# Start-up reordering in the one-level part: order of the first loads, timing of the S3 sums and stores, first splits, and the first extra matmuls of unit 1

A Trainium2 kernel in raw Bass, reviewed for correctness before it was run.

## The reference

~~~python
import numpy as np
import jax
import jax.numpy as jnp
def _softmax(x, axis=-1):
    return jax.nn.softmax(x, axis=axis)
def _gelu(x):
    return jax.nn.gelu(x, approximate=True)
def _silu(x):
    return jax.nn.silu(x)
def _sigmoid(x):
    return jax.nn.sigmoid(x)
def _layernorm(x, axis=-1, eps=1e-05):
    m = jnp.mean(x, axis=axis, keepdims=True)
    v = jnp.var(x, axis=axis, keepdims=True)
    return (x - m) / jnp.sqrt(v + eps)
def _scatter_add(tgt, idx, src, axis=0):
    return tgt.at[idx].add(src)
def _segment_sum(src, seg, n):
    return jax.ops.segment_sum(src, seg, n)
kernel_name = 'mk_cond_resid_d2_seqx_r2_b44e0b'
def setup_inputs(seed: int=0):
    np.random.seed(seed)
    _w = jnp.asarray
    def _rec_inputs():
        import jax
        import jax.numpy as jnp
        _rk = jax.random.key(seed)
        x = -0.000125 + 0.9999 * jax.random.normal(jax.random.fold_in(_rk, 1), (8, 512, 2048), jnp.float32)
        _lenS = 512 - jax.random.randint(jax.random.fold_in(_rk, 7), (8,), 0, max(1, 512 // 4) + 1, jnp.int32)
        _lenS2 = 512 - jax.random.randint(jax.random.fold_in(_rk, 8), (8,), 0, max(1, 512 // 4) + 1, jnp.int32)
        itok_B_3_7 = jax.random.randint(jax.random.fold_in(_rk, 11), (8,), 3, 8, jnp.int32)
        itok_B_0_15 = jax.random.randint(jax.random.fold_in(_rk, 12), (8,), 0, 16, jnp.int32)
        return (x, itok_B_3_7, itok_B_0_15)
    x, itok_B_3_7, itok_B_0_15 = _rec_inputs()
    def _L0_cond_setup():
        import jax, jax.numpy as jnp
        import numpy as np
        RANK = 16
        ALPHA = 16.0
        SCALING = ALPHA / RANK
        N_ADAPTERS = 8
        IN_F = 2048
        OUT_F = 2048
        BATCH = 4
        SEQ = 1024
        key = jax.random.key(seed)
        kx, ka, kb, ki = jax.random.split(key, 4)
        x = jax.random.normal(kx, (BATCH, SEQ, IN_F), dtype=jnp.float32)
        A = jax.random.normal(ka, (N_ADAPTERS, OUT_F, RANK), dtype=jnp.float32) * 0.02
        B = jax.random.normal(kb, (N_ADAPTERS, RANK, IN_F), dtype=jnp.float32) * 0.02
        adapter_ids = jax.random.randint(ki, (BATCH,), 0, N_ADAPTERS, dtype=jnp.int32)
        return {'x': x, 'A': A, 'B': B, 'adapter_ids': adapter_ids}
    _L0_cond_all = _L0_cond_setup()
    _L0_cond_in = {k: v for k, v in _L0_cond_all.items() if k in ('A', 'B')}
    del _L0_cond_all
    def _L1_cond_setup():
        import jax, jax.numpy as jnp
        import numpy as np
        SCALING = 16.0 / 16
        key = jax.random.key(seed)
        k1, k2, k3, k4, k5 = jax.random.split(key, 5)
        B, S, D_IN, D_OUT, R, N_ADPT = (8, 1024, 2048, 2048, 16, 16)
        x = jax.random.normal(k1, (B, S, D_IN), dtype=jnp.float32)
        adapter_indices = jax.random.randint(k2, (B,), 0, N_ADPT, dtype=jnp.int32)
        W = jax.random.normal(k3, (D_IN, D_OUT), dtype=jnp.float32) * 0.02
        lora_A = jax.random.normal(k4, (N_ADPT, D_IN, R), dtype=jnp.float32) * 0.02
        lora_B = jax.random.normal(k5, (N_ADPT, R, D_OUT), dtype=jnp.float32) * 0.02
        return {'x': x, 'adapter_indices': adapter_indices, 'W': W, 'lora_A': lora_A, 'lora_B': lora_B}
    _L1_cond_all = _L1_cond_setup()
    _L1_cond_in = {k: v for k, v in _L1_cond_all.items() if k in ('W', 'lora_A', 'lora_B')}
    del _L1_cond_all
    return {'x': x, 'itok_B_3_7': itok_B_3_7, 'itok_B_0_15': itok_B_0_15, 'L0_cond_A': _L0_cond_in['A'], 'L0_cond_B': _L0_cond_in['B'], 'L1_cond_W': _L1_cond_in['W'], 'L1_cond_lora_A': _L1_cond_in['lora_A'], 'L1_cond_lora_B': _L1_cond_in['lora_B']}
def reference(x, itok_B_3_7, itok_B_0_15, L0_cond_A, L0_cond_B, L1_cond_W, L1_cond_lora_A, L1_cond_lora_B):
    import jax
    import jax.numpy as jnp
    def _L0_cond_ref(x, A, B, adapter_ids):
        import jax, jax.numpy as jnp
        import numpy as np
        RANK = 16
        ALPHA = 16.0
        SCALING = ALPHA / RANK
        N_ADAPTERS = 8
        IN_F = 2048
        OUT_F = 2048
        BATCH = 4
        SEQ = 1024
        B_sel = B[adapter_ids]
        A_sel = A[adapter_ids]
        Bx = jnp.einsum('bni,bri->bnr', x, B_sel)
        out = jnp.einsum('bnr,bor->bno', Bx, A_sel)
        return out * SCALING
    def _L1_cond_ref(x, adapter_indices, W, lora_A, lora_B):
        import jax, jax.numpy as jnp
        import numpy as np
        SCALING = 16.0 / 16
        base_out = jnp.einsum('bsi,io->bso', x, W)
        A = lora_A[adapter_indices]
        Bm = lora_B[adapter_indices]
        xr = jnp.einsum('bsi,bir->bsr', x, A)
        lora_out = jnp.einsum('bsr,bro->bso', xr, Bm)
        return base_out + lora_out * SCALING
    x = x + _L0_cond_ref(x, L0_cond_A, L0_cond_B, itok_B_3_7)
    x = x + _L1_cond_ref(x, itok_B_0_15, L1_cond_W, L1_cond_lora_A, L1_cond_lora_B)
    return x
_drawn_inputs = setup_inputs
def setup_inputs(seed=0):
    import zlib
    import numpy as np
    out = dict(_drawn_inputs(seed))
    spreads = {}
    factors = {}
    for name, (base, spread) in spreads.items():
        noise = np.random.default_rng([zlib.crc32(name.encode()), seed]).standard_normal(out[name].shape)
        drawn = base * np.exp(spread * noise) if base else spread * noise
        out[name] = jnp.asarray(drawn.astype(out[name].dtype))
    for name, factor in factors.items():
        out[name] = (out[name] * factor).astype(out[name].dtype)
    return out
~~~

## The kernel before

This version passed the check below.

Parts that the change does not touch are left out, as marked.

~~~python
from contextlib import ExitStack
import concourse.bass as bass
from concourse import mybir
F32 = mybir.dt.float32
F32R = mybir.dt.float32r
I32 = mybir.dt.int32
ALU = mybir.AluOpType
P = 128
P1, P2, P6, P7, P4, P3, P5 = range(7)
PRODUCTS, UNITS = 7, 8
X11, X12, X21, X22 = range(4)
S2, S3, F3, F5 = range(4)
A11, A12, A21, A22 = range(4)
P_PRODUCTS = (P1, P2, P7, P4)
M1, M2, M6, M7, M4, M3, M5 = range(7)
Q1, Q2, Q6, Q5, Q7, Q3, Q4 = range(7)
Q_UNITS = 14
CHAIN = (Q1, Q6, Q7, Q4)
C11, C12, C21, C22 = range(4)
ADDS = {Q1: ((C11, True),), Q2: ((C11, False),), Q6: ((C12, True),), Q5: ((C12, False), (C22, True)),
        Q7: ((C22, False),), Q3: ((C12, False),), Q4: ((C21, True),)}
LAST_OF = {C11: Q2, C12: Q3, C22: Q7, C21: Q4}
W_QUARTER = {Q1: (0, 0), Q2: (0, 1), Q4: (1, 1)}
X_TILE = {Q1: 0, Q2: 1, Q6: 0, Q5: 0, Q7: 2, Q3: 3, Q4: 1}
X_QUARTER = (0, 2, 1, 3)
W_BLOCK = {M1: A11, M2: A12, M4: A22}
W_SUM = {M7: S3, M6: S2, M3: F3, M5: F5}
FIRST_OF = {P1: M1, P2: M2, P7: M7, P6: M6, P4: M4, P3: M3, P5: M5}
X_BLOCK = {M1: (0, 0), M2: (1, 0), M7: (0, 1), M6: (0, 0), M4: (1, 0), M3: (1, 1), M5: (1, 1)}
IN_OF = (M1, M2, M7, M3)
IN_Q = (Q1, Q2, Q7, Q3)
SLOT = {Q1: 0, Q2: 0, Q7: 1, Q3: 1}
GROUP = {M2: (0, 1, 0, 0), M7: (1, 0, 1, 1), M4: (0, 1, 0, 0), M5: (1, 0, 1, 1)}
FIN = {4: (C11, 0), 5: (C11, 1), 9: (C22, 0), 10: (C22, 1), 11: (C12, 0), 12: (C12, 1)}
# ... lines 35 to 38 left out
def one_level(nc, ctx, own, shared, xT, A0n, B0, W, A1, B1, yT):
    NB = shared.ids.shape[2]
    NA0, _, C, R = A0n.shape
    NA1 = B1.shape[0]
    N = xT.shape[5]
    D = C * P
    HC = C // 2
    HD = D // 2
    PAIRS = NB // 4
    LAST = PAIRS * PRODUCTS * UNITS
    BANKS, RAWS, STAGES = 5, 4, 4
# ... lines 50 to 68 left out
    FIRST = PRODUCTS * UNITS
# ... lines 70 to 107 left out
    def a0_due(n):
        if 0 <= n < 3:
            return [(0, 0), (0, 1)] if n == 0 else [(0, n + 1)]
        due = slot_due(n)
        if due and n >= 4 and due[0] in P_PRODUCTS[1:]:
            return [(P_PRODUCTS.index(due[0]), due[1])]
        return []
    def finds_p(n):
# ... lines 116 to 119 left out
    JOB_TILE = {js3: 0, js1: 4, js2: 6, js4: 2}
    JOB_WHEN = {(js3, 0): 4, (js3, 1): 5, (js1, 0): 5, (js2, 0): 6, (js1, 1): 6, (js2, 1): 7, (js4, 0): 8, (js4, 1): 8}
    LAST_READ = {js3: js2, js1: js1, js2: js4, js4: js4}
# ... lines 123 to 127 left out
    PLACES = RAWS + 3 + 4
# ... lines 129 to 151 left out
    def sb(name, shape, dt=F32):
        return own.enter_context(nc.sbuf_tensor(name, shape, dt))
    def sem(name):
        return ctx.enter_context(nc.semaphore(name))
# ... lines 156 to 161 left out
    x_raw = [None] * 4
    for i in (X12, X21, X22, X11):
        x_raw[i] = sb(f"x_raw{i}", [P, HC, N])
    u2 = sb("u2", [P, UNITS, N])
# ... lines 166 to 178 left out
    with ExitStack() as last:
        a0_hi, a0_lo = (last.enter_context(nc.sbuf_tensor(name, [P, HC, P], F32R)) for name in ("a0_hi", "a0_lo"))
        q1 = last.enter_context(nc.sbuf_tensor("q1", [P, 2, N], F32))
    with ExitStack() as last:
        w_more = [last.enter_context(nc.sbuf_tensor(f"w_more{i}", [P, 2, N], F32)) for i in range(3)]
    s2 = [u3[:, 4 + 2 * i:6 + 2 * i, :] for i in range(2)] + [lr_raw[:, :].rearrange("p (c n) -> p c n", c=2)]
    a0_raw = u3[:, 0:4, :].rearrange("p m n -> p (m n)").rearrange("p (b c r) -> p b c r", b=NB, c=C)
    a1_raw = u3[:, 4:8, :].rearrange("p m n -> p (m n)").rearrange("p (b c r) -> p b c r", b=NB, c=C)
    a0_late = lr_raw[:, :].rearrange("p (b c r) -> p b c r", b=NB, c=HC)
    ids_loaded = shared.ids_loaded
    x_loaded = [[sem(f"x_loaded{i}{j}") for j in range(4)] for i in range(4)]
# ... lines 190 to 197 left out
    u3_stored = [sem(f"u3_stored{g}") for g in range(2)]
    a0_loaded = sem("a0_loaded")
    a0_late_loaded = sem("a0_late_loaded")
    a1_loaded = sem("a1_loaded")
# ... lines 202 to 214 left out
    sum_begun = sem("sum_begun")
    postsum_done = sem("postsum_done")
    w_hi_done = sem("w_hi_done")
    w_ready = sem("w_ready")
# ... lines 219 to 273 left out
    def w_tile(n):
# ... lines 275 to 279 left out
        if n in place_of:
# ... lines 281 to 285 left out
            t = i - RAWS - 3
            return {IN_U3: u3, IN_X12: x_raw[X12], IN_X11: x_raw[X11]}[region_of[n]][:, 2 * t:2 * t + 2, :]
        return w_raw[n % RAWS]
    def w_came(n):
# ... lines 290 to 305 left out
    def sum_kept(kind, u):
        if kind == S3:
            return s3_stored[u % 4], 16 * (u // 4 + 1)
        if kind == S2:
# ... lines 310 to 313 left out
    def gpsimd(pool, early):
# ... lines 315 to 328 left out
        def load_lr(i):
            p, b, half, _ = lr_plan[i]
            if i == 0:
                pool.wait_ge(b1_copied, 16 * NB)
                pool.wait_ge(a0_ready, 4 * len(P_PRODUCTS))
            else:
# ... lines 335 to 379 left out
        pool.wait_ge(ids_loaded, 32)
        for b in range(NB):
            pool.dma_start(a0_raw[:, b, :, :], A0n[bass.ds(id0(b), 1), :, :, :].rearrange("a p c r -> (a p) c r")
                           ).then_inc(a0_loaded, 16)
        load_in(0)
        for b in range(NB):
            pool.dma_start(a1_raw[:, b, :, :], A1[bass.ds(id1(b), 1), :, :, :].rearrange("a p c r -> (a p) c r")
                           ).then_inc(a1_loaded, 16)
        for n in range(LAST + 1):
# ... lines 389 to 407 left out
            if n == unit(0, P7, 0):
                pool.wait_ge(w_ready, unit(0, P6, 5) + 1)
                pool.wait_ge(s2_stored[2], 16 * 2)
                for b in range(NB):
                    pool.dma_start(a0_late[:, b, :, :], A0n[bass.ds(id0(b), 1), :, HC:C, :]
                                   .rearrange("a p c r -> (a p) c r")).then_inc(a0_late_loaded, 16)
                for b in range(NB):
                    pool.dma_start(lrw[b, R:2 * R, :], B1[bass.ds(id1(b), 1), :, :].rearrange("a r n -> (a r) n")
                                   ).then_inc(b1_copied, 16)
# ... lines 417 to 430 left out
    def sync(sp, early):
        def load_x(p, i, j):
            if p and i == X21:
                sp.wait_ge(w_ready, unit(0, P5, 4 + j) + 1)
# ... lines 435 to 440 left out
            elif p:
                user = {X11: P5, X22: P3}[i]
                sp.wait_ge(x_ready, 4 * ((p - 1) * PRODUCTS + user) + j + 1)
            elif i in (X12, X22):
# ... lines 445 to 448 left out
        def raw_free(n):
            p, o, u = at(n)
            if o == P1:
                sp.wait_ge(postsum_done, u + 1)
            elif two_blocks(p, o):
                sp.wait_ge(presum_done, presums.index(n) + 1)
            else:
                sp.wait_ge(w_ready, n + 1)
        def load_raw(n):
            _, o, u = at(n)
            if n >= RAWS:
                raw_free(n - RAWS)
            if o == P7:
                sp.wait_ge(*sum_kept(S3, u))
                src = unit_of(w_sum[S3], u)
            else:
                src = unit_of(W[{P1: A11, P2: A12, P6: A22, P4: A22, P3: A12, P5: A21}[o]], u)
            sp.dma_start(w_raw[n % RAWS][:, :, :], src).then_inc(w_loaded[n % RAWS], 16)
        def store_sum(kind, u):
            if kind == S2:
                sp.dma_start(unit_of(w_sum[S2], u), s2[u % 3]).then_inc(s2_stored[u % 3], 16)
                return
            sp.dma_start(unit_of(w_sum[S3], u), s3_tile(u)).then_inc(s3_stored[u % 4], 16)
        def load_a21(u):
            sp.dma_start(s3_tile(u), unit_of(W[A21], u)).then_inc(x_loaded[X22 if u > 3 else X12][u % 4], 16)
        def store_kept(n):
# ... lines 475 to 478 left out
        def load_second(n):
            _, o, u = at(n)
            if o == P6:
                if u < 2:
                    sp.wait_ge(a1_ready, 2)
                elif u > 2:
                    sp.wait_ge(w_ready, n - 3 + 1)
                    sp.wait_ge(s2_stored[u % 3], 16 * (u // 3))
                sp.wait_ge(*sum_kept(S3, u))
                sp.dma_start(w_tile(n)[:, :, :], unit_of(w_sum[S3], u)).then_inc(s2_loaded[u % 3], 16)
                return
            use = keep_use(n)
# ... lines 491 to 523 left out
                sp.dma_start(lr_more[2 * R * c:2 * R * (c + 1), :], lrw[2 * p + b, :, HD:D]
                             ).then_inc(lr_more_loaded, 16)
        def load_weights(n):
            _, o, u = at(n)
            i, region = place_of[n], region_of[n]
            uses = place_uses[i]
            before = uses[uses.index(n) - 1] if uses.index(n) else None
            if before is not None and region_of[before] == region:
                for pair in place_free(before):
                    sp.wait_ge(*pair)
            elif i < RAWS:
                raw_free(FIRST - RAWS + i)
            elif region is None:
                sp.wait_ge(*unit_end(unit(0, P4, 7)))
                sp.wait_ge(p_added, 6)
            else:
                t = i - RAWS - 3
                sp.wait_ge(*{IN_U3: (u3_stored[t // 2], 64), IN_X12: (x_ready, 4 * (PRODUCTS + P7) + t + 1),
                             IN_X11: (x_ready, 4 * (PRODUCTS + P5) + t + 1)}[region])
            kind = {P6: S2, P7: S3, P3: F3, P5: F5}.get(o)
            if kind is None:
                src = unit_of(W[{P1: A11, P2: A12, P4: A22}[o]], u)
            else:
                sp.wait_ge(*sum_kept(kind, u))
                src = unit_of(w_sum[kind], u)
            sp.dma_start(w_tile(n)[:, :, :], src).then_inc(w_loaded[i], 16)
        def store_job(o, k, e):
            n = unit(1, o, JOB_TILE[k] + e)
            sp.wait_ge(job_summed, job_no[o, k, e])
            sp.dma_start(w_ops[FIRST_OF[o], k, :, 2 * e:2 * e + 2, :], w_tile(n)[:, :, :]
                           ).then_inc(job_stored[place_of[n]], 16)
        load_x(0, X11, 0)
        load_raw(0)
        load_x(0, X11, 1)
        load_raw(1)
        load_a21(0)
        load_x(0, X11, 2)
        load_raw(2)
        load_a21(1)
        load_x(0, X11, 3)
        load_raw(3)
        for n in range(-1, LAST + 1):
            p, o, u = at(n)
            if RAWS <= n + RAWS < FIRST:
                load_raw(n + RAWS)
            if n < 0 or p == 0:
                if 0 <= n + 3 < UNITS:
                    load_a21(n + 3)
                if o == P1 and 2 <= u < 6:
                    load_x(0, X21, u - 2)
                if o == P2 and u < 4:
                    load_x(0, X12, u)
                    load_x(0, X22, u)
            if 0 <= n < LAST and p + 1 < PAIRS:
                if (o, u) in ((P4, 1), (P4, 2), (P4, 3), (P4, 4)):
                    load_x(p + 1, X12, (2, 0, 3, 1)[u - 1])
                if o == P3 and 2 <= u < 6:
                    load_x(p + 1, X22, u - 2)
                if o == P5 and 1 <= u < 5:
                    load_x(p + 1, X11, u - 1)
            if 0 < p < PAIRS and o == P1 and u < 4:
                load_x(p, X21, u)
            if n + 1 < UNITS:
                sp.wait_ge(postsum_done, n + 2)
                store_sum(S3, n + 1)
            if unit(0, P6, 0) <= n + 1 < unit(0, P7, 0):
                sp.wait_ge(presum_done, presums.index(n + 1) + 1)
                store_sum(S2, at(n + 1)[2])
            if 0 <= n + 1 < LAST and keep_use(n + 1) is not None:
                store_kept(n + 1)
            for m in range(unit(0, P6, 0), unit(0, P7, 0)):
                if n == (unit(0, P2, 3 + at(m)[2]) if at(m)[2] < 3 else m - 2):
                    load_second(m)
            for m in range(unit(0, P3, 0), unit(1, P1, 0)):
                if n == (unit(0, P4, 2) + keep_use(m) if keep_use(m) < 4 else m - 4):
                    load_second(m)
            for s, (i, done) in enumerate(LATE_T2):
                if n == (LATE_T2[s - 1][1] + 1 if s and LATE_T2[s - 1][0] == i else done - 1):
                    for k in range(3):
                        load_late_t2(s, k)
            if n + 3 in place_of:
                load_weights(n + 3)
            if n in lr_load_at and lr_plan[lr_load_at[n]][1:3] == (1, 0):
                load_lr_more(lr_load_at[n])
            for use in job_sums.get(n - 1, []):
                store_job(*use)
            early(n)
    def sync_end(sp):
        for s in range(STAGES):
            uses = len(stage_plan[s::STAGES])
            sp.wait_ge(stage_stored[s], 16 * uses)
        for g in range(2):
            sp.wait_ge(u2_stored[g], 64 * PAIRS)
            sp.wait_ge(u3_stored[g], 64 * PAIRS)
    def scalar(act, early):
        def w_split(n):
            p, o, u = at(n)
            if n >= 2:
                act.wait_ge(*unit_end(n - 2))
            if n in presums:
                act.wait_ge(presum_done, presums.index(n) + 1)
            else:
                act.wait_ge(*w_came(n))
            act.copy(w_hi[n % 2][:, :, :], w_tile(n)[:, :, :]).then_inc(w_hi_done, 1)
        def x_split(q, j):
            p, o = divmod(q, PRODUCTS)
            if q:
                act.wait_ge(*unit_end((q - 1) * UNITS + 4 + j))
            i = {P1: X11, P2: X21, P6: X11, P7: X12, P4: X21, P3: X22, P5: X11}[o]
            if o in (P1, P2, P3):
                act.wait_ge(x_loaded[i][j], 16 * (p + 1 + {X21: 4 * p, X22: 1}.get(i, 0)))
# ... lines 635 to 643 left out
        def a0_split(a, j):
            kh = a % 2
            if a:
                act.wait_ge(*unit_end(P_PRODUCTS[a - 1] * UNITS + 4 + j))
            act.wait_ge(a0_late_loaded if a == 3 else a0_loaded, 16 * NB)
            src = a0_late[:, :, 2 * j:2 * j + 2, :] if a == 3 else \
                a0_raw[:, :, kh * HC + 2 * j:kh * HC + 2 * j + 2, :]
            act.copy(a0_hi[:, 2 * j:2 * j + 2, :].rearrange("p c (b r) -> p c b r", b=NB),
                     src.rearrange("p b c r -> p c b r")).then_inc(a0_hi_done, 1)
        def a1_split(kh):
            act.wait_ge(a1_loaded, 16 * NB)
            if kh:
                act.wait_ge(*unit_end(UNITS - 1))
            act.copy(lr_w[0][:, :].rearrange("p (c b r) -> p c b r", c=HC, b=NB),
                     a1_raw[:, :, kh * HC:(kh + 1) * HC, :].rearrange("p b c r -> p c b r")).then_inc(a1_hi_done, 1)
        def in_split(b, half):
# ... lines 660 to 689 left out
            act.wait_ge(join_done, b + 1)
            if b == 2:
                act.wait_ge(fix_mm_done, 2 * UNITS)
            elif b > 2:
                act.wait_ge(tile_done, tile(b // 2 - 1, P5 if b % 2 else P4, 7) + 1)
            elif b == 1:
                pass
            act.copy(val[b % 2][:, :], j_ps[:, :]).then_inc(val_hi_done, 1)
        def p_copy(g):
            act.wait_ge(*unit_end(4 * g + 3))
            act.copy(q1[:, g, :], p_ps[:, :]).then_inc(p_copied, 1)
        def fix(q):
            s = stage_at["fix", 1, q]
            act.wait_ge(*stage_free(s - STAGES))
            if s % STAGES < 2:
                act.wait_ge(lr_less_done, 1)
            act.wait_ge(fix_mm_done, q + 1)
            act.copy(stage[s % STAGES][:, :], (j_ps, p_ps)[q % 2][:, :]).then_inc(fix_done, 1)
        act.dma_start(ids[:, 0, :], shared.ids0).then_inc(ids_loaded, 16)
        act.dma_start(ids[:, 1, :], shared.ids1).then_inc(ids_loaded, 16)
        for n in range(-1, LAST + 1):
            p, o, u = at(n)
            if u in (0, 4) and n > 0:
                bp, bo, bu = at(n - 1)
                if bo == P1:
                    copy_first(bp, bu)
                if bp == 0 and bo == P1:
                    p_copy(bu // 4)
            if n == LAST:
                break
            due = slot_due(n)
            if n < 0 and due:
                x_split(*due)
            if n + 1 < LAST:
                w_split(n + 1)
            if n >= 0 and due:
                x_split(*due)
            if unit(1, P1, 0) < n <= unit(1, P2, 0):
                fix(2 * (n - unit(1, P1, 1)) + 1)
            if p == 0:
                for a, j in a0_due(n):
                    a0_split(a, j)
                if (o, u) in ((P1, 2), (P2, 1)):
                    a1_split(o)
                if (o, u) == (P2, 6):
                    act.wait_ge(*unit_end(unit(0, P2, 5)))
                    act.copy(g_sb[:, :], j_ps[:, P:2 * P]).then_inc(g_copied, 1)
            if n in stk_at:
                in_split(*stk_at[n])
            if n in join_at:
                val_split(join_at[n])
            if n in lr_split_at:
                lr_split(lr_split_at[n])
            if n in j_split_at:
                j_split(j_split_at[n])
            if n in lrv_at:
                lrv_split(lrv_at[n])
            if p == 1 and o == P1:
                fix(2 * u)
            if u in (3, 7) and n >= 0:
                for t in range(3):
                    if o == P1:
                        copy_first(p, u - 3 + t)
            early(n)
    def vector(dve, early):
        def w_add(n):
            p, o, u = at(n)
# ... lines 757 to 775 left out
        def w_split(n):
            dve.wait_ge(w_hi_done, n + 1)
            dve.tensor_tensor(w_lo[n % 2][:, :, :], w_tile(n)[:, :, :],
                              w_hi[n % 2][:, :, :].bitcast(F32), ALU.subtract).then_inc(w_ready, 1)
        def w_second(n):
            dve.wait_ge(x_loaded[X22 if n > 3 else X12][n % 4], 16)
            dve.tensor_tensor(s3_tile(n), s3_tile(n), w_raw[n % RAWS][:, :, :], ALU.subtract
                              ).then_inc(postsum_done, 1)
        def x_split(q, j):
            o = q % PRODUCTS
            i = {P1: X11, P2: X21, P6: X11, P7: X12, P4: X21, P3: X22, P5: X11}[o]
            dve.wait_ge(x_hi_done, 4 * q + j + 1)
            dve.tensor_tensor(b_lo[:, 2 * j:2 * j + 2, :], x_raw[i][:, 2 * j:2 * j + 2, :],
# ... lines 789 to 795 left out
        def t2(p, j):
            dve.wait_ge(t3_done, 4 * p + j + 1)
            dve.wait_ge(x_ready, 4 * (p * PRODUCTS + P1) + j + 1)
            dve.tensor_tensor(two(X11, j), two(X11, j), two(X12, j), ALU.subtract).then_inc(t2_done, 1)
        def t4(p, j):
            dve.wait_ge(t2_done, 4 * p + j + 1)
            dve.wait_ge(x_ready, 4 * (p * PRODUCTS + P2) + j + 1)
            dve.tensor_tensor(two(X21, j), two(X21, j), two(X11, j), ALU.subtract).then_inc(t4_done, 1)
        def t1(p, j):
            dve.wait_ge(t4_done, 4 * p + j + 1)
            dve.wait_ge(x_ready, 4 * (p * PRODUCTS + P6) + j + 1)
            dve.tensor_tensor(two(X11, j), two(X22, j), two(X11, j), ALU.subtract).then_inc(t1_done, 1)
        def add(p, o, m):
            t = tile(p, o, m)
# ... lines 810 to 840 left out
        def a0_split(a, j):
            kh = a % 2
            dve.wait_ge(a0_hi_done, 4 * a + j + 1)
            src = a0_late[:, :, 2 * j:2 * j + 2, :] if a == 3 else \
                a0_raw[:, :, kh * HC + 2 * j:kh * HC + 2 * j + 2, :]
            dve.tensor_tensor(a0_lo[:, 2 * j:2 * j + 2, :].rearrange("p c (b r) -> p c b r", b=NB),
                              src.rearrange("p b c r -> p c b r"),
                              a0_hi[:, 2 * j:2 * j + 2, :].rearrange("p c (b r) -> p c b r", b=NB).bitcast(F32),
                              ALU.subtract).then_inc(a0_ready, 1)
        def a1_split(kh):
            dve.wait_ge(a1_hi_done, kh + 1)
            dve.tensor_tensor(lr_w[1][:, :].rearrange("p (c b r) -> p c b r", c=HC, b=NB),
                              a1_raw[:, :, kh * HC:(kh + 1) * HC, :].rearrange("p b c r -> p c b r"),
                              lr_w[0][:, :].rearrange("p (c b r) -> p c b r", c=HC, b=NB).bitcast(F32),
                              ALU.subtract).then_inc(a1_ready, 1)
        def in_split(b, half):
# ... lines 857 to 925 left out
                dve.wait_ge(job_summed, job_no[o, js2, e])
                dve.tensor_tensor(b, b, d, ALU.subtract).then_inc(job_summed, 1)
        dve.wait_ge(eye_done, 2)
        for n in range(-1, LAST + 1):
            p, o, u = at(n)
            if n == LAST:
                early(n)
            if u in (0, 4) and n > 0:
                bp, bo, bu = at(n - 1)
                if P1 < bo < P5:
                    add(bp, bo, bu)
                if bo == P5:
                    add_last(bp, bu - 2)
                if bp == 0 and bo in P_PRODUCTS[1:]:
                    p_add(P_PRODUCTS.index(bo), bu // 4)
            ends_p5 = u in (0, 4) and n > 0 and at(n - 1)[1] == P5
            if n < LAST:
                if n < 0:
                    w_add(0)
                if ends_p5:
                    add_last(at(n - 1)[0], at(n - 1)[2] - 1)
                if n >= 0:
                    if o == (P1 if p else P2) and (1 if p else 3) <= u < (5 if p else 7):
                        t3(p, u - (1 if p else 3))
                    if o == P2 and (1 if p else 4) <= u < (5 if p else 8):
                        t2(p, u - (1 if p else 4))
                    if o == P6 and 1 <= u < 5:
                        t4(p, u - 1)
                    if o == P7 and 1 <= u < 5:
                        t1(p, u - 1)
                due = slot_due(n)
                if n < 0 and due:
                    x_split(*due)
                if n + 1 < LAST:
                    w_split(n + 1)
                if n >= 0 and due:
                    x_split(*due)
                if n == 0:
                    w_second(0)
                    half = j_raw[:, :, :, :]
                    sums = [eye[:, d * P // 2:(d + 1) * P // 2].rearrange("p (w s r) -> p w s r", w=2, s=2)
                            for d in range(2)]
                    for d in range(2):
                        dve.tensor_tensor(half[:, 2 * d, :, :], sums[d][:, :, 0, :], sums[d][:, :, 1, :], ALU.add
                                          ).then_inc(j_base_done, 1)
                    dve.wait_ge(j_base_done, 2)
                    dve.tensor_tensor(half[:, 1:4:2, :, :], half[:, 0:1, :, :].broadcast_to([P, 2, 2, R]),
                                      half[:, 2:3, :, :].broadcast_to([P, 2, 2, R]), ALU.add
                                      ).then_inc(j_base_done, 1)
                    dve.wait_ge(j_base_done, 3)
                    dve.tensor_copy(half[:, 0:4:2, :, :], half[:, 1:4:2, :, :]).then_inc(j_base_done, 1)
                if p == 0:
                    for a, j in a0_due(n):
                        a0_split(a, j)
                    if (o, u) in ((P1, 2), (P2, 1)):
                        a1_split(o)
                    if (o, u) == (P2, 6):
                        dve.wait_ge(g_copied, 1)
                        dve.tensor_tensor(g_sb[:, :], j_ps[:, 0:P], g_sb[:, :], ALU.add).then_inc(g_done, 1)
                if n in stk_at:
                    b, h = stk_at[n]
                    if b % 2 and h:
                        in_sum(b)
                    in_split(b, h)
                if n in join_at:
                    val_split(join_at[n])
                if n in lr_split_at:
                    if lr_plan[lr_split_at[n]][1:3] == (1, 0):
                        lr_less(lr_split_at[n])
                    lr_split(lr_split_at[n])
                if n in j_split_at:
                    j_split(j_split_at[n])
                if n in lrv_at:
                    lrv_split(lrv_at[n])
                if n >= 0 and n + 1 < UNITS:
                    w_second(n + 1)
            if ends_p5:
                if n == LAST:
                    add_last(at(n - 1)[0], at(n - 1)[2] - 1)
                add_last(at(n - 1)[0], at(n - 1)[2])
            if n == LAST:
                continue
            if n >= 0 and u in (3, 7):
                if P1 < o < P5:
                    for t in range(3):
                        add(p, o, u - 3 + t)
                if o == P5:
                    add_last(p, u - 3)
            early(n)
            for use in job_sums.get(n, []):
                job_sum(*use)
            if n in late_t2_at:
                late_t2(late_t2_at[n])
            if n + 2 in presums:
                w_add(n + 2)
    def tensor(pe):
        def in_mm(b, half, slots):
            pe.wait_ge(in_ready, 2 * b + half + 1)
            first = half == 0 and slots[0] == 0
            if first and b:
                pe.wait_ge(lrv_ready, b)
            for j in slots:
                for c in (2 * j, 2 * j + 1):
                    cols = in_stk[:, c, :, :, :, :].rearrange("p d w s r -> p (d w s r)")
                    for x in (b_hi, b_lo):
                        last = pe.matmul(lr_ps[:, :], cols, x[:, c, :], start=(first and c == 0 and x is b_hi),
                                         stop=(half == 1 and c == HC - 1 and x is b_lo))
# ... lines 1033 to 1090 left out
                pe.matmul(j_ps[:, 0:P], eye[:, :], eye[:, :], start=True, stop=True)
        wake()
        for n in range(LAST):
            p, o, u = at(n)
            q, g, j = n // UNITS, u // 4, u % 4
            in_group = adds_lr(p, o)
            if n == 0:
                first_unit()
                continue
            pe.wait_ge(w_ready, n + 1)
            if g == 0:
                pe.wait_ge(x_ready, 4 * q + j + 1)
            for t in range(4):
                m = 4 * g + t
                k = tile(p, o, m)
                bank = y_ps[k % BANKS]
                if j == 0 and k >= BANKS:
                    pe.wait_ge(*bank_free(k - BANKS))
                for c in range(2):
                    for w, x in ((w_hi, b_hi), (w_hi, b_lo), (w_lo, b_hi)):
                        last = pe.matmul(bank[:, :], w[n % 2][:, c, t * P:(t + 1) * P], x[:, 2 * j + c, :],
                                         start=(j == 0 and c == 0 and w is w_hi and x is b_hi),
                                         stop=(j == 3 and c == 1 and w is w_lo and not in_group))
                if t == 3 and n in plain_at and not finds_p(n):
                    last.then_inc(unit_done, 1)
                if j == 3 and in_group:
                    last = lr_out(p, o, m, bank, False)
                if j == 3:
                    last.then_inc(tile_done, 1)
                if t == 0 and n in join_at:
                    join(join_at[n])
                if n == 1 and t == 1:
                    p_mm(0, 0, 0, 0).then_inc(unit_done, 1)
                    in_mm(0, 0, (0,))
                if p == 1 and o == P1 and t % 2:
                    fix(2 * u + t // 2)
            if finds_p(n):
                if o == P1 and g:
                    g_mm(0, j)
                if o == P2 and 2 <= u < 6:
                    g_mm(1, u - 2)
                a = P_PRODUCTS.index(o)
                p_mm(n, a, g, j).then_inc(unit_done, 1)
            if o in (P1, P7) and g == 0:
                in_mm(2 * p + (o == P7), 0, (j,))
            if (o, u) in ((P1, 7), (P4, 7)):
                pe.wait_ge(x_ready, 4 * (q + 1) + 2)
                in_mm(2 * p + (o == P4), 1, (0, 1))
            if (o, u) in ((P2, 0), (P3, 0)):
                pe.wait_ge(x_ready, 4 * q + 4)
                in_mm(2 * p + (o == P3), 1, (2, 3))
    part = Part()
    part.gpsimd, part.sync, part.scalar, part.vector, part.tensor = gpsimd, sync, scalar, vector, tensor
    part.sync_end = sync_end
    part.LAST, part.unit, part.tile = LAST, unit, tile
    part.unit_end, part.bank_free, part.sum_kept, part.job_kept = unit_end, bank_free, sum_kept, job_kept
    part.w_hi_done, part.w_ready, part.x_hi_done, part.x_ready = w_hi_done, w_ready, x_hi_done, x_ready
    part.tile_done, part.in_hi_done, part.in_ready, part.in_mm_done = tile_done, in_hi_done, in_ready, in_mm_done
    part.in_summed, part.lrv_hi_done, part.lrv_ready = in_summed, lrv_hi_done, lrv_ready
    part.j_hi_done, part.j_ready, part.join_done = j_hi_done, j_ready, join_done
    part.val_hi_done, part.val_ready, part.lr_hi_done, part.lr_ready = val_hi_done, val_ready, lr_hi_done, lr_ready
    part.g_stored = g_stored
    part.late_t2_stored, part.LATE_T2S = late_t2_stored, len(LATE_T2)
    part.u2_stored, part.u3_stored, part.stage_stored, part.stage_plan = u2_stored, u3_stored, stage_stored, stage_plan
    part.region_free, part.RAWS = region_free, RAWS
# ... lines 1156 to 1158 left out
def two_level(nc, ctx, own, shared, first, xT, B0, W, A1, yT):
    NB = shared.ids.shape[2]
    NA0, NA1 = B0.shape[0], A1.shape[0]
    R = B0.shape[3]
    N = xT.shape[5]
    C = 16
    LAST = 7 * Q_UNITS
    TMPS, WEIGHTS, SLOTS = 4, 2, 2
    F = first.LAST
# ... lines 1168 to 1171 left out
    LAST_Q = LAST // 2 - 1
    LAST_PARTS = ((0, 2), (2, 1), (3, 1))
# ... lines 1174 to 1232 left out
    FIXES = len(fix_plan)
# ... lines 1234 to 1331 left out
    def sb(name, shape, dt=F32):
        return own.enter_context(nc.sbuf_tensor(name, shape, dt))
    def sem(name):
        return ctx.enter_context(nc.semaphore("q_" + name))
# ... lines 1336 to 1355 left out
    PAIR_AT = (5, 2)
# ... lines 1357 to 1430 left out
    def r_ready(r):
        if r < 2:
            return [first.bank_free(first.tile(1, P5, 5))] if r == 0 else [(val_ready, JOINS)]
# ... lines 1434 to 1580 left out
    def sync(sp):
        def load_x(mo, i):
            c = X_QUARTER[i]
            if mo:
# ... lines 1585 to 1637 left out
        def early(n):
# ... lines 1639 to 1642 left out
            if n == F - 7:
                load_x(M1, 0)
            if n == F - 6:
                load_x(M1, 1)
            if n == F - 3:
                load_x(M1, 2)
                load_x(M1, 3)
        def rest():
            for n in range(LAST):
# ... lines 1652 to 1654 left out
                if mo < M5 and u in (5, 7, 9, 11):
                    i = {5: 0, 7: 2, 9: 3, 11: 1}[u]
                    if not x_kept(mo + 1, i):
                        load_x(mo + 1, i)
                if n % 2 == 0 and n // 2 + WEIGHTS < 49:
                    load_w(n // 2 + WEIGHTS)
# ... lines 1661 to 1998 left out
    def tensor(pe):
# ... lines 2000 to 2010 left out
        def in_mm(mo, po):
# ... lines 2012 to 2015 left out
            if begins:
                pe.wait_ge(*((lrv_ready, JOINS + 1) if mo == M7 else first.bank_free(first.tile(1, P5, 6))))
# ... lines 2018 to 2023 left out
        def join(i):
            if i % 2:
                pe.wait_ge(val_ready, JOINS + i)
            else:
                before = [s for s in lr_bank if lr_tiles[s][0] < join_unit[i] and lr_bank[s] == 0]
                pe.wait_ge(*(lr_read(before[-1]) if before else first.bank_free(first.tile(1, P5, 7))))
# ... lines 2030 to 2035 left out
        def rest():
            for n in range(LAST):
# ... lines 2038 to 2040 left out
                for t in (2 * h, 2 * h + 1):
# ... lines 2042 to 2045 left out
                    elif q == 0:
                        pe.wait_ge(*first.bank_free(first.tile(1, P5, t + 1)))
# ... lines 2048 to 2076 left out
def lora_residual_program(nc, xT, ids0, ids1, A0n, B0, W, A1, B1, yT):
    NB = ids0.shape[1]
    _, _, C, R = A0n.shape
    N = xT.shape[5]
    with ExitStack() as ctx:
        def sb(name, shape, dt=F32):
            return ctx.enter_context(nc.sbuf_tensor(name, shape, dt))
        def hbm(name, shape):
            return nc.dram_tensor(name, shape, F32).ap()
        shared = Part()
        shared.w_sum = hbm("w_sum", (4, 4, P, 4, N))
        shared.w_ops = hbm("w_ops", (7, 4, P, 4, N))
        shared.lrw = hbm("lrw", (NB, 2 * R, C * P))
        shared.g_kept = hbm("g_kept", (P, P))
        shared.t2_kept = hbm("t2_kept", (4, P, 2, 2, N))
        shared.eye = sb("eye", [P, P])
        shared.j_hi = sb("j_hi", [P, P], F32R)
        shared.j_lo = sb("j_lo", [P, P], F32R)
        shared.ids = sb("ids", [1, 2, NB], I32)
        shared.ids0, shared.ids1 = ids0, ids1
        shared.w_hi = sb("w_hi", [P, 2, 4, N // 2], F32R)
# ... lines 2098 to 2100 left out
        shared.ps = ctx.enter_context(nc.psum_tensor("ps", [P, 8, N], F32))
        shared.ids_loaded = ctx.enter_context(nc.semaphore("ids_loaded"))
        shared.eye_done = ctx.enter_context(nc.semaphore("eye_done"))
# ... lines 2104 to 2132 left out
_INS = ["xT", "ids0", "ids1", "A0n", "B0", "W", "A1", "B1"]
def kernel(x, itok_B_3_7, itok_B_0_15, L0_cond_A, L0_cond_B, L1_cond_W, L1_cond_lora_A, L1_cond_lora_B):
# ... lines 2135 to 2154 left out
    for name in _INS:
        a = np.ascontiguousarray(laid[name])
        arrays[f"in_{name}"] = a
        args.append(nc.dram_tensor(f"in_{name}", a.shape, mybir.dt.from_np(a.dtype), kind="ExternalInput").ap())
    out = nc.dram_tensor("out_y", (nb * c // 2, P, 2, n), F32, kind="ExternalOutput").ap()
# ... lines 2160 to 2163 left out
~~~

## The change

The change shortens the opening of the kernel. The sync engine issues the four X11 quarters and four A11 weight units in pairs and holds the later pairs back, so that the adapter rows in `a0_raw` get DMA bandwidth early. The A21 loads, `w_second` and the S3 stores move one unit later, because nothing needs them at once. The second x quarter is split before the second weight unit, the P and stacked-input matmuls of unit 1 sit later in that unit, and the P6 second operands from unit 3 on are fetched one unit earlier.

~~~diff
--- before.py
+++ after.py
@@ -551,25 +551,22 @@
             n = unit(1, o, JOB_TILE[k] + e)
             sp.wait_ge(job_summed, job_no[o, k, e])
             sp.dma_start(w_ops[FIRST_OF[o], k, :, 2 * e:2 * e + 2, :], w_tile(n)[:, :, :]
                            ).then_inc(job_stored[place_of[n]], 16)
-        load_x(0, X11, 0)
-        load_raw(0)
-        load_x(0, X11, 1)
-        load_raw(1)
+        for u in range(4):
+            if u > 1:
+                sp.wait_ge(a0_loaded, 16 * NB // 2 * (u - 1))
+            load_x(0, X11, u)
+            load_raw(u)
         load_a21(0)
-        load_x(0, X11, 2)
-        load_raw(2)
         load_a21(1)
-        load_x(0, X11, 3)
-        load_raw(3)
         for n in range(-1, LAST + 1):
             p, o, u = at(n)
             if RAWS <= n + RAWS < FIRST:
                 load_raw(n + RAWS)
             if n < 0 or p == 0:
-                if 0 <= n + 3 < UNITS:
-                    load_a21(n + 3)
+                if 2 <= n + 2 < UNITS:
+                    load_a21(n + 2)
                 if o == P1 and 2 <= u < 6:
                     load_x(0, X21, u - 2)
                 if o == P2 and u < 4:
                     load_x(0, X12, u)
@@ -582,18 +579,18 @@
                 if o == P5 and 1 <= u < 5:
                     load_x(p + 1, X11, u - 1)
             if 0 < p < PAIRS and o == P1 and u < 4:
                 load_x(p, X21, u)
-            if n + 1 < UNITS:
-                sp.wait_ge(postsum_done, n + 2)
-                store_sum(S3, n + 1)
+            if 0 <= n < UNITS:
+                sp.wait_ge(postsum_done, n + 1)
+                store_sum(S3, n)
             if unit(0, P6, 0) <= n + 1 < unit(0, P7, 0):
                 sp.wait_ge(presum_done, presums.index(n + 1) + 1)
                 store_sum(S2, at(n + 1)[2])
             if 0 <= n + 1 < LAST and keep_use(n + 1) is not None:
                 store_kept(n + 1)
             for m in range(unit(0, P6, 0), unit(0, P7, 0)):
-                if n == (unit(0, P2, 3 + at(m)[2]) if at(m)[2] < 3 else m - 2):
+                if n == (unit(0, P2, 3 + at(m)[2]) if at(m)[2] < 3 else m - 3):
                     load_second(m)
             for m in range(unit(0, P3, 0), unit(1, P1, 0)):
                 if n == (unit(0, P4, 2) + keep_use(m) if keep_use(m) < 4 else m - 4):
                     load_second(m)
@@ -717,13 +714,13 @@
                     p_copy(bu // 4)
             if n == LAST:
                 break
             due = slot_due(n)
-            if n < 0 and due:
+            if n < 1 and due:
                 x_split(*due)
             if n + 1 < LAST:
                 w_split(n + 1)
-            if n >= 0 and due:
+            if n >= 1 and due:
                 x_split(*due)
             if unit(1, P1, 0) < n <= unit(1, P2, 0):
                 fix(2 * (n - unit(1, P1, 1)) + 1)
             if p == 0:
@@ -953,16 +950,15 @@
                         t4(p, u - 1)
                     if o == P7 and 1 <= u < 5:
                         t1(p, u - 1)
                 due = slot_due(n)
-                if n < 0 and due:
+                if n < 1 and due:
                     x_split(*due)
                 if n + 1 < LAST:
                     w_split(n + 1)
-                if n >= 0 and due:
+                if n >= 1 and due:
                     x_split(*due)
                 if n == 0:
-                    w_second(0)
                     half = j_raw[:, :, :, :]
                     sums = [eye[:, d * P // 2:(d + 1) * P // 2].rearrange("p (w s r) -> p w s r", w=2, s=2)
                             for d in range(2)]
                     for d in range(2):
@@ -996,10 +992,10 @@
                 if n in j_split_at:
                     j_split(j_split_at[n])
                 if n in lrv_at:
                     lrv_split(lrv_at[n])
-                if n >= 0 and n + 1 < UNITS:
-                    w_second(n + 1)
+                if 0 <= n < UNITS:
+                    w_second(n)
             if ends_p5:
                 if n == LAST:
                     add_last(at(n - 1)[0], at(n - 1)[2] - 1)
                 add_last(at(n - 1)[0], at(n - 1)[2])
@@ -1118,10 +1114,11 @@
                 if j == 3:
                     last.then_inc(tile_done, 1)
                 if t == 0 and n in join_at:
                     join(join_at[n])
-                if n == 1 and t == 1:
+                if n == 1 and t == 2:
                     p_mm(0, 0, 0, 0).then_inc(unit_done, 1)
+                if n == 1 and t == 3:
                     in_mm(0, 0, (0,))
                 if p == 1 and o == P1 and t % 2:
                     fix(2 * u + t // 2)
             if finds_p(n):
~~~

## The check

The check is the build for the chip, then a run in the instruction-level simulator with its race detector on. The run must end, and the outputs must be finite and agree with the reference within bounds. The ways it can end:

A. it passes
B. a data race: two accesses to the same memory (SBUF, PSUM or DRAM) that nothing orders, a PSUM bank conflict among them
C. a semaphore race: a wait that different increments can meet, or an increment or clear that is not ordered with a wait and can change what the wait sees
D. deadlock or hang: instructions wait on each other for ever, whether the build finds the cycle, the simulator stops, or the run times out
E. NaN or inf turns up in an output or on the way
F. wrong values: finite, but they differ from the reference by more than the check allows
G. a read of memory that was never written or still holds another tile's data, or an access out of bounds
H. the build refuses the kernel: no space, an operand or instruction that the hardware rules do not allow, or a check of the builder such as low-precision accumulation
I. the chip stops the program with an error

## The review, before the run

**Prologue pacing on `a0_loaded` (least trusted).** The new line is `sp.wait_ge(a0_loaded, 16 * NB // 2 * (u - 1))`. With NB = 8 it waits for 64 at u = 2 and for 128 at u = 3.

The semaphore is raised by eight `pool.dma_start(a0_raw[:, b, :, :], ...).then_inc(a0_loaded, 16)`. These are issued back to back with no wait between them, so the total is 128. The 128 wait is the full count and is unambiguous.

The 64 wait is not. Any four finished transfers reach it, and so do partial counts from all eight. The Trainium skill's DMA page says DMAs in flight on one semaphore do not complete in order, and that an intermediate count does not say which data landed.

No data depends on this wait, since SP goes on to load `x_raw[X11]` and `w_raw`, so values cannot suffer. As a semaphore protocol, though, different increments can meet it. The visible group waits elsewhere take complete counts: `ids_loaded, 32`, `a1_loaded, 16 * NB`, `a0_late_loaded, 16 * NB`. Reused buffers have per-slot semaphores: `w_loaded[n % RAWS]`, `s2_stored[u % 3]`, `x_loaded[i][j]`. This is the only visible wait at half of an unordered group, and a detector that checks semaphores should object to it.

**Deadlock in the prologue.** Pool's a0 loads need only `ids_loaded` at 32, which the scalar queue raises first. They need nothing from SP, so SP gets past both waits. Safe.

**A21, `w_second` and S3 stores.**
- `load_a21(0)` and `load_a21(1)` are in the prologue, and `load_a21(n + 2)` covers 2..7 at n = 0..5. Each unit is loaded once.
- `w_second(n)` runs once for n = 0..7, giving eight `postsum_done` increments in order.
- SP at n first runs `load_raw(n + 4)`, which waits for `postsum_done >= n + 1`. That needs A21 unit n, issued two SP trips earlier, so there is no cycle.
- `store_sum(S3, n)` waits for the same count and ends at n = 7. `load_x(0, X12/X22, ...)` starts at n = 8, so every store it depends on is already issued.
- `w_raw[n % 4]` is freed only after `w_second(n)`. Both `w_split(n)` readers finish before it, in vector trip n - 1.

**P6 second operand at m - 3.** For u = 3 the load is issued at P6 unit 0.
- It waits for `w_ready >= m - 2`, so both split readers of the old slot are done. It also waits for `s2_stored[u % 3] >= 16 * (u // 3)`.
- The store of u - 3 was issued at SP trip m - 4. The next store on that semaphore comes at m - 1, so this count is exact.
- In the same trip SP already waited for the presum of unit m - 2. Vector performs that presum after `w_split(m - 3)`, so the `w_ready` wait cannot block for ever.

**Split order at n = 0.** Scalar and vector both change to `n < 1` before `w_split` and `n >= 1` after it. The order of `x_hi_done` against `w_hi_done` therefore agrees on the two engines. Neither step waits on a result of the other. Safe.

**PE.** `p_mm(0, 0, 0, 0)` moves to t == 2 and still gives unit 0's `unit_done` before unit 1's `p_mm`. `in_mm(0, 0, (0,))` at t == 3 still precedes slot 1. Accumulation starts keep their order and the banks are unchanged. Scalar's `w_split(2)` waits for `unit_end(0)`, which PE raises in unit 1 behind `w_ready` 2, `x_ready` 2 and `a0_ready` 1; scalar and vector do those splits in trip n = 0, before `w_split(2)`, so there is no cycle.

**Numerics, shapes, space.** No operand, dtype or allocation changes. The subtractions are the same. Every tile read is still preceded by its load wait.

The remaining doubt is whether the detector treats one Pool queue's DMAs as ordered, or ignores a wait that guards no data. Either would let this version pass.

A 0.32, B 0.03, C 0.58, D 0.03, E 0.01, F 0.01, G 0.01, H 0.01, I 0.00

Forecast: C

## The result

The version failed with a semaphore race.

~~~text
SemaphoreRace: SP (I-1220) waits for semaphore $162 a0_loaded >= 64, which can be met by Pool (I-69) (incremented it to 16), Pool (I-83) (incremented it to 32), Pool (I-97) (incremented it to 48), Pool (I-111) (incremented it to 64) and also by Pool (I-97) (incremented it to 48), Pool (I-111) (incremented it to 64), Pool (I-125) (incremented it to 80), Pool (I-139) (incremented it to 96): on hardware the wait may pass after either.
~~~

## The repair

A later version passed the same check. Against the failing version:

~~~diff
--- before.py
+++ after.py
@@ -547,20 +547,22 @@
                 sp.wait_ge(*sum_kept(kind, u))
                 src = unit_of(w_sum[kind], u)
             sp.dma_start(w_tile(n)[:, :, :], src).then_inc(w_loaded[i], 16)
         def store_job(o, k, e):
             n = unit(1, o, JOB_TILE[k] + e)
             sp.wait_ge(job_summed, job_no[o, k, e])
             sp.dma_start(w_ops[FIRST_OF[o], k, :, 2 * e:2 * e + 2, :], w_tile(n)[:, :, :]
                            ).then_inc(job_stored[place_of[n]], 16)
         for u in range(4):
-            if u > 1:
-                sp.wait_ge(a0_loaded, 16 * NB // 2 * (u - 1))
+            if u == 2:
+                sp.wait_ge(w_hi_done, 2)
+            if u == 3:
+                sp.wait_ge(a0_loaded, 16 * NB)
             load_x(0, X11, u)
             load_raw(u)
         load_a21(0)
         load_a21(1)
         for n in range(-1, LAST + 1):
             p, o, u = at(n)
             if RAWS <= n + RAWS < FIRST:
                 load_raw(n + RAWS)
             if n < 0 or p == 0:
~~~

## Why

The fault is the new prologue line `sp.wait_ge(a0_loaded, 16 * NB // 2 * (u - 1))`. With NB = 8, which the 64 in the message confirms, it waits for 64 at u = 2 and for 128 at u = 3. Only the wait for 64 is named.

`a0_loaded` is raised in Pool's loop over `b`, eight times by 16, once for each transfer into `a0_raw[:, b, :, :]`. No wait stands between the eight transfers. They can all be in flight together, and no wait orders their increments.

A count of 64 is as much as four of the transfers add, but the program does not say which transfers it comes from. In the simulated run I-69, I-83, I-97 and I-111 brought the semaphore to 16, 32, 48 and 64. The message then gives a second set that sums to 64: I-97, I-111, I-125 and I-139. Both sets are whole transfers.

By the Trainium skill's page on DMA, the count on the chip need not come from whole transfers. Each participating SDMA engine posts its own +1, so 64 can also be made of parts of all eight transfers. The tool's message names only whole transfers, which no wait orders, and says that the wait may pass after either set.

The wait for 128 does not have this weakness. The eight transfers visible above add up to exactly 128, so it can pass only when all have finished.

The repair splits the waits.

- At u = 3 it waits for `a0_loaded, 16 * NB`, which is 128. This is the same value the failing expression gave at u = 3, now written as the full count.
- At u = 2 it drops `a0_loaded` and waits for `w_hi_done, 2`. That semaphore is raised by 1 by each `act.copy` in the scalar `w_split`. One engine executes these in program order, so 2 can only mean that the copies for units 0 and 1 are done.

Removing the half-count wait is the cure. The prologue no longer contains a wait that different transfers can meet, so the checker is not merely silenced. The order among the Pool transfers is unchanged; the program has stopped depending on it.

The new wait does not close a cycle. The copy for unit 1 needs weight unit 1, which SP issues at u = 1, before the wait. In the scalar trip n = 0 the x split comes before that copy and needs an X11 quarter. `slot_due` is left out, but the text under The change calls it the second quarter, which SP issues at u = 1, and the repaired version ran to the end. `a0_split(0, 0)` comes after `w_split(1)` in that trip, so `w_hi_done` reaches 2 without waiting for `a0_loaded`.

The rest of the change stays in place in the version that passed and has nothing to do with this failure. That covers the A21 loads at n + 2, `w_second(n)`, `store_sum(S3, n)`, `load_second` at m - 3, the `n < 1` split order and the moved `p_mm` and `in_mm`.

A smaller repair would delete only the wait at u = 2 (not run). The evidence does not settle what either version gains in time, nor whether the choice of `w_hi_done` for pacing matters beyond removing the race.

## On a chip

No wrong value is to be expected on a chip: the loose wait only lets the X11 and weight loads start earlier or later, and the version before issued those same loads with no wait on `a0_loaded` and passed. The real reader of `a0_raw`, `a0_split` on the scalar engine, waits for the full `16 * NB`, and the vector split behind it waits for `a0_hi_done`. This rests on the code and the earlier passing run; the skill's DMA page supports that the count of 64 really is ambiguous on hardware, so the pacing could vary from run to run.

## The review in hindsight

The review named the right line, the right value and the right letter. The deciding step was to evaluate the expression for both trips (64 and 128), then to look at the producers and see eight transfers "issued back to back with no wait between them". From that it separated the full count, which is unambiguous, from the half count, which any four transfers can meet.

It also kept apart two questions that are easily merged. It said that "No data depends on this wait", so values cannot suffer, and still held that a check on semaphores should object.

Its closing doubt was whether the detector treats one Pool queue's transfers as ordered, or ignores a wait that guards no data. For the increments that this wait counts, the message answers no to both: those it lists all come from Pool, and the wait it rejects only paces loads.

The repaired run supports its clearing of the A21, S3, P6, split-order and PE changes, since all of them stay in the version that passed.

## What to carry to other kernels

When a change adds a wait on a DMA semaphore, list every transfer that raises it and ask which of them can be in flight together. If several can, a threshold below the total of all of them does not say which have finished; half the total can be met by different sets, and the race detector refused it here even though the wait was there only for pacing. The repair paces instead on `w_hi_done`, which one compute engine raises in program order; that count says nothing about which of the Pool transfers have landed, and such a wait must also be checked for cycles.
